# A change to a kernel

A Trainium2 kernel in raw Bass. Each change is traced through the code before it is run; then its result is given, and at the end why.

## The inputs

From the reference program:

~~~python
kernel_name = 'mk_decoder_preln_d2_seqx_r8_0bf1c4'
~~~

The reference program's inputs, by name, type and shape:

~~~text
x: float32 [2, 512, 128]
ctx_1024: float32 [2, 77, 128]
L0_attn_Wq: float32 [128, 128]
L0_attn_Wk: float32 [128, 128]
L0_attn_Wv: float32 [128, 256]
L0_attn_Wg: float32 [128, 256]
L0_attn_gk_w1: float32 [128, 16]
L0_attn_gk_w2: float32 [16, 128]
L0_attn_gk_b: float32 [128]
L0_attn_Wo: float32 [256, 128]
L0_attn_rms_w: float32 [64]
L0_xattn_in_proj_weight: float32 [384, 128]
L0_xattn_in_proj_bias: float32 [384]
L0_xattn_out_w: float32 [128, 128]
L0_xattn_out_b: float32 [128]
L0_ffn_ln1_weight: float32 [128]
L0_ffn_ln1_bias: float32 [128]
L0_ffn_ln2_weight: float32 [128]
L0_ffn_ln2_bias: float32 [128]
L0_ffn_qkv_weight: float32 [192, 128]
L0_ffn_proj_weight: float32 [128, 128]
L0_ffn_router_weight: float32 [8, 128]
L0_ffn_moe_w1: float32 [8, 128, 256]
L0_ffn_moe_w2: float32 [8, 256, 128]
L1_attn_wq: float32 [128, 1024]
L1_attn_wk: float32 [128, 1024]
L1_attn_wv: float32 [128, 1024]
L1_attn_wo: float32 [1024, 128]
L1_attn_rel_bias: float32 [32, 16]
L1_xattn_w_sim: float32 [384]
L1_xattn_b_sim: float32 [1]
L1_xattn_W_qv: float32 [512, 128]
L1_xattn_b_qv: float32 [128]
L1_ffn_W_in: float32 [128, 512]
L1_ffn_b_in: float32 [512]
L1_ffn_W_out: float32 [512, 128]
L1_ffn_b_out: float32 [128]
~~~

## The kernel

This version passes the check below. Parts that the changes do not touch are left out, as marked.

~~~python
from contextlib import ExitStack
import numpy as np
import concourse.bass as bass
from concourse import mybir
F32 = mybir.dt.float32
F16 = mybir.dt.float16
ALU = mybir.AluOpType
ACT = mybir.ActivationFunctionType
AX = mybir.AxisListType
P = 128
NT = 8
NG = 2
TG = 4
TOK = NT * P
S = TG * P
# ... lines 16 to 27 left out
XW = P + XH
KX_PIECE = 4
NKX = NG * (XH // KX_PIECE)
NE, FF = 8, 256
KVH = 4
TH, TD = 16, 64
# ... lines 34 to 40 stand in the diff
JOBS = len(PROJECTIONS)
SPLIT_JOBS = 4
JOB_BANK = 7
FIRST_BANKS = (6, 7, 4, 5, 6, 7)
JOBS_FROM = 1
STRIP = 2 * S - P
# ... lines 47 to 53 left out
COL = {n: i for i, n in enumerate(COLS)}
# ... lines 55 to 66 left out
def build(nc, x, cols, rows, wa, gk2, wb, wc, ctx_rows, cst, spread, of_head, onehot, rel_bias, w1, w2, twqkv, two, out):
    bias_dram = nc.dram_tensor("bias_rows", [TH, P, NREL], F32, kind="Internal").ap()
    stack = ExitStack()
    with stack:
# ... lines 71 to 74 left out
        bank = [stack.enter_context(nc.psum_tensor(f"bank{i}", [P, 512], F32)) for i in range(8)]
# ... lines 76 to 95 left out
        X = sb("X", [P, NT, P])
# ... lines 97 to 99 left out
        YT = sb("YT", [P, TOK])
# ... lines 101 to 112 left out
        strip = [sb(f"strip{u}", [P, 2, STRIP]) for u in range(2)]
# ... lines 114 to 119 left out
        with ExitStack() as held:
# ... lines 121 to 143 left out
            ST = gla("ST", [P, 4, DV])
# ... lines 145 to 151 left out
        with ExitStack() as held:
# ... lines 153 to 165 left out
            AT = moe("AT", [P, NT, P])
# ... lines 167 to 181 left out
        with ExitStack() as held:
# ... lines 183 to 187 left out
            TK = [t5(f"TK{u}", [P, 2, TOK], F16) for u in range(2)]
            TV = [t5(f"TV{u}", [P, NT, P]) for u in range(2)]
            SN = t5("SN", [P, RING, 2, S])
            nmx = t5("nmx", [P, RING, 2])
            psm = t5("psm", [P, RING, 2])
            rps = t5("rps", [P, RING, 2])
# ... lines 194 to 200 stand in the diff
        RH = sb("RH", [P, NG, XS])
        rowj = sb("rowj", [1, NG * XS])
        M = sb("M", [P, NT])
        AS = sb("AS", [P, NT, XS])
        asum = sb("asum", [P, NT])
        arec = sb("arec", [P, NT])
# ... lines 207 to 223 left out
        HT = sb("HT", [P, FB, TOK])
        names = """ld_x ld_cs ld_a ld_b ld_c ld_d bias_dma dve_c act_c qx_ready konst_ready
            ln_var ln_rstd ln_y ln_tp ln_yt x_done
            qk_mm h1_mm h1_ready gl_mm u_ready l_ready g_ready e_ready kp_ready qs_ready kp_tp kpt_ready vg_mm vg_ready
            a_mm am_ready kv_mm st_ready o_mm ob_ready sq_ready ss_ready sr_ready og_ready ot_mm ot_ready go_mm
            kv_x_mm kb_ready kx_ready vx_ready vs_mm vs_ready vb_ready qt_mm qt_hi qt_ready xb_ready s_mm px_sub px_ready pt_mm pt_ready xo_mm cx_ready ct_mm ct_ready co_mm
# ... lines 230 to 236 stand in the diff
        block = stack.enter_context(nc.Block())
        @block.sync
        def _(sp):
            xr = x.rearrange("(t p) d -> p t d", p=P)
            for g in range(NG):
                sp.dma_start(X[:, TG * g:TG * g + TG, :], xr[:, TG * g:TG * g + TG, :]).then_inc(sm["ld_x"], 16)
# ... lines 243 to 247 left out
            sp.dma_start(rowp[:, :], bass.AP(tensor=rows.tensor, offset=rows.offset, ap=[[0, P], [1, NROW]])).then_inc(sm["ld_b"], 16)
            for r in range(P // GV):
                sp.dma_start(rmsc[GV * r:GV * r + GV, :], bass.AP(tensor=rows.tensor, offset=rows.offset + ROW["rms"], ap=[[1, GV], [1, 1]])).then_inc(sm["ld_b"], 16)
# ... lines 251 to 260 left out
            sp.dma_start(band[:, :, :], bass.AP(tensor=bias_dram.tensor, offset=P - 1, ap=[[NREL - 1, P], [P * NREL, TH], [1, BAND]])).then_inc(sm["ld_band"], 16)
            def load_w1(e, u):
                sp.dma_start(w1s[u][:, :], w1[bass.ds(e, 1), :, :].rearrange("e p f -> p (e f)")).then_inc(sm[f"w1_ld{u}"], 16)
            def load_w2(e, u):
                sp.dma_start(w2s[u][:, :, :], w2[bass.ds(e, 1), :, :].rearrange("e (c p) d -> p (e c) d", p=P)).then_inc(sm[f"w2_ld{u}"], 16)
# ... lines 266 to 274 left out
            def pair_qkv(pair, u):
                src = twqkv.rearrange("p (n c) -> p n c", n=3)[:, :, bass.ds(pair * P, P)]
                sp.dma_start(wqkv[u][:, :, :], src).then_inc(sm[f"tw{u}"], 16)
            sp.wait_ge(sm["x_done"], 4)
            sp.dma_start(WO[:, :, :], two.rearrange("(n p) c -> p n c", p=P)).then_inc(sm["ld_wo"], 16)
            for pair in range(PAIRS):
# ... lines 281 to 293 left out
        def _(pool):
            gp = nc.gpsimd
            gp.memset(konst[:, 0:1], EPS).then_inc(sm["konst_ready"], 1)
            gp.memset(konst[:, 1:2], 1.0).then_inc(sm["konst_ready"], 1)
            gp.memset(reset[:, :], 1.0).then_inc(sm["konst_ready"], 1)
            pool.wait_ge(sm["konst_ready"], 3)
            gp.memset(reset[:, :].rearrange("p (c s) -> p c s", s=CH)[:, :, 0:1], 0.0).then_inc(sm["konst_ready"], 1)
            for tile, value in ((QX, 0.0), (AM, 0.0)):
                gp.memset(tile[:, :, :, :], value).then_inc(sm["konst_ready"], 1)
            gp.memset(ones[:, :], 1.0).then_inc(sm["konst_ready"], 1)
            pool.wait_ge(sm["ld_b"], 64)
            o = wA[:, WA["o"]:WA["o"] + 2 * P]
            gp.tensor_tensor(o, o, rmsc[:, :].to_broadcast([P, 2 * P]), ALU.mult).then_inc(sm["go_weight"], 1)
            pool.wait_ge(sm["konst_ready"], KONST)
            pool.wait_ge(sm["qs_ready"], 2)
            for h in range(GH):
                r = slice(GK * h, GK * h + GK)
                pool.wait_ge(sm["qx_ready"], GH + h)
                gp.tensor_copy(QX[r, TG:NT, h, :], QS[r, S:TOK].rearrange("p (t c) -> p t c", c=P)).then_inc(sm["qx_ready"], 1)
            pool.wait_ge(sm["qx_ready"], 2 * GH)
            def expand_keys(part, b, h):
                k = KB[:, b * XS:b * XS + XS].rearrange("p (o s) -> p o s", o=1).to_broadcast([P, KX_PIECE, XS])
                m = cs[:, CS["head16"] + h:CS["head16"] + h + KX_PIECE].rearrange("p (h o) -> p h o", o=1).to_broadcast([P, KX_PIECE, XS])
                gp.tensor_tensor(KX[:, part, b, h:h + KX_PIECE, :], k, m, ALU.mult).then_inc(sm["kx_ready"], 1)
            pool.wait_ge(sm["ld_cs"], 16)
            pool.wait_ge(sm["kb_ready"], 1)
            for part in range(2):
# ... lines 321 to 323 left out
                if part == 0:
                    gp.tensor_tensor(KH[:, :], KB[:, :], ones[:, 0:1].to_broadcast([P, NG * XS]), ALU.mult).then_inc(sm["kx_ready"], 1)
                    pool.wait_ge(sm["kx_ready"], NKX + 1)
                    gp.tensor_tensor(KB[:, :], KB[:, :], KH[:, :], ALU.subtract).then_inc(sm["kx_ready"], 1)
                    pool.wait_ge(sm["kx_ready"], NKX + 2)
            pool.wait_ge(sm["ld_d"], 48)
            for b in range(NG):
                gp.tensor_copy(VB[:, :, b, P:XW], ofh[:, :, :]).then_inc(sm["vb_ready"], 1)
            for k in range(XCH // 2):
                pool.wait_ge(sm["vs_ready"], k + 1)
                for c in (2 * k, 2 * k + 1):
                    for b in range(NG):
                        v = VB[:, c, b, 0:P].rearrange("p (h d) -> p h d", d=XD)
                        m = ofh[:, c, :].rearrange("p (h o) -> p h o", o=1).to_broadcast([P, XH, XD])
                        gp.tensor_tensor(v, v, m, ALU.mult).then_inc(sm["vb_ready"], 1)
            for g in range(NG):
# ... lines 340 to 342 left out
                gp.tensor_tensor(XB[:, t, :], X[:, t, :], b, ALU.add).then_inc(sm["xb_ready"], 1)
            def split_weights(name, e, u):
                dst, w = {"w1": (w1p[u], w1s[u][:, :]), "w2": (w2p[u], w2s[u][:, :, :].rearrange("p c d -> p (c d)"))}[name]
                pool.wait_ge(sm[f"{name}_ld{u}"], (e - u) * 8 + 16)
                gp.tensor_tensor(dst[:, 0, :], w, ones[:, 0:1].to_broadcast([P, FF]), ALU.mult).then_inc(sm[f"{name}_split"], 1)
                pool.wait_ge(sm[f"{name}_split"], e * 2 + 1)
                gp.tensor_tensor(dst[:, 1, :], w, dst[:, 0, :], ALU.subtract).then_inc(sm[f"{name}_split"], 1)
# ... lines 350 to 352 left out
            for t in range(TG):
# ... lines 354 to 356 left out
                gp.tensor_copy(a, v).then_inc(sm["at_pool"], 1)
            for g in range(NG):
                t = slice(TG * g, TG * g + TG)
                pool.wait_ge(sm["h2_ready"], g + 1)
                gp.tensor_tensor(X[:, t, :], X[:, t, :], H2[:, t, :], ALU.add).then_inc(sm["xh_ready"], 1)
# ... lines 362 to 370 left out
            def strip_part(pair, u, part):
                h, n = part // 3, part % 3
                src = band[:, bass.ds(pair * 2 + h, 1), :].rearrange("p o c -> p (o c)")
                side = (STRIP - BAND) // 2
                if n == 0:
                    ins = gp.tensor_copy(strip[u][:, h, side:side + BAND], src)
                elif n == 1:
                    ins = gp.tensor_copy(strip[u][:, h, 0:side], src[:, 0:1].to_broadcast([P, side]))
                else:
                    ins = gp.tensor_copy(strip[u][:, h, side + BAND:STRIP], src[:, BAND - 1:BAND].to_broadcast([P, side]))
                ins.then_inc(sm["strip_ready"], 1)
# ... lines 382 to 385 left out
            def split_part(i, u, part):
                w = wqkv[u][:, :, :].rearrange("p n c -> p (n c)")
                if part == 0:
                    pool.wait_ge(sm[f"tw{u}"], (i + 1) * 16)
                    gp.tensor_tensor(WP[u][:, 0, :], w, ones[:, 0:1].to_broadcast([P, 3 * P]), ALU.mult).then_inc(sm["tw_split"], 1)
                else:
                    pool.wait_ge(sm["tw_split"], (i * 2 + u) * 2 + 1)
                    gp.tensor_tensor(WP[u][:, 1, :], w, WP[u][:, 0, :], ALU.subtract).then_inc(sm["tw_split"], 1)
# ... lines 394 to 400 stand in the diff
                        if part == 0:
                            pool.wait_ge(sm["pj_mm"], (i * 2 + u + 1) * JOBS)
                        split_part(i + 1, u, part)
                for u in range(2):
                    part = 2 * (s - (ROWS * (u + 1) + 2))
                    if 0 <= part < 6 and not last:
                        if part == 0:
                            pool.wait_ge(sm["ttr_ready"], (i * BODY + ROWS * (u + 1)) * 2)
# ... lines 409 to 411 left out
            for g in range(NG):
# ... lines 413 to 415 left out
                gp.tensor_tensor(XB[:, t, :], X[:, t, :], b, ALU.add).then_inc(sm["xb_ready"], 1)
            for g in range(NG):
# ... lines 418 to 420 left out
                gp.tensor_tensor(XB[:, t, :], X[:, t, :], b, ALU.add).then_inc(sm["xb_ready"], 1)
        @block.scalar
        def _(act):
# ... lines 424 to 430 left out
            def rstd_of(n, g):
                t = slice(TG * g, TG * g + TG)
                act.wait_ge(sm["ln_var"], nth_norm(n, g))
                link(sc.activation(lnv[:, t], mv[:, t, 1], ACT.Ln, bias=eps))
                sc.activation(rstd[:, t], lnv[:, t], ACT.Exp, scale=-0.5).then_inc(sm["ln_rstd"], 1)
            def take_yt(m, g, scale=None, bias=None):
                act.wait_ge(sm["ln_tp"], 2 * m + g + 1)
                dst = YT[:, S * g:S * g + S]
                if scale is None:
                    ins = sc.copy(dst, bank[6 + g][:, :])
                else:
                    ins = sc.activation(dst, bank[6 + g][:, :], ACT.Identity, bias=bias, scale=scale)
# ... lines 443 to 449 left out
            for g in range(NG):
                act.wait_ge(sm["h1_mm"], g + 1)
                sc.copy(H1[:, S * g:S * g + S], bank[4 + g][0:LR, :]).then_inc(sm["h1_ready"], 1)
            for g in range(NG):
# ... lines 454 to 456 left out
                link(sc.activation(LA[:, c], LA[:, c], ACT.Exp, scale=-1.0))
                sc.activation(LA[:, c], LA[:, c], ACT.Ln, bias=one).then_inc(sm["l_ready"], 1)
            act.wait_ge(sm["ld_a"], 48)
            act.wait_ge(sm["vx_ready"], 1)
            sc.activation(KB[:, :], bank[7][:, 0:NG * XS], ACT.Identity, bias=col("bk")).then_inc(sm["kb_ready"], 1)
            act.wait_ge(sm["bias_mm"], 1)
            sc.copy(biasr[:, :], bank[6][0:TH, :]).then_inc(sm["bias_ready"], 1)
            act.wait_ge(sm["konst_ready"], KONST)
            for g in range(NG):
                c = slice(S * g, S * g + S)
                act.wait_ge(sm["g_ready"], g + 1)
                sc.activation(E1[:, c], GC[:, c], ACT.Exp, scale=1 / 16)
                sc.activation(E2[:, c], GC[:, c], ACT.Exp, scale=-1 / 16)
                sc.activation(ED[:, CB * g:CB * g + CB], dG[:, CB * g:CB * g + CB], ACT.Exp, scale=1 / 16)
                sc.activation(E0[:, c], G[:, c], ACT.Exp, scale=1 / 16).then_inc(sm["e_ready"], 1)
            act.wait_ge(sm["qs_ready"], 1)
            for h in range(GH):
                r = slice(GK * h, GK * h + GK)
                sc.copy(QX[r, 0:TG, h, :], QS[r, 0:S].rearrange("p (t c) -> p t c", c=P)).then_inc(sm["qx_ready"], 1)
            for g in range(NG):
                act.wait_ge(sm["kp_tp"], g + 1)
                sc.copy(KPT[:, TG * g:TG * g + TG, :], bank[4 + g][:, :].rearrange("p (t c) -> p t c", c=P)).then_inc(sm["kpt_ready"], 1)
                if g == 0:
                    act.preload_act_table_set("silu_and_others")
            def take_o(t):
                act.wait_ge(sm["o_mm"], t + 1)
                sc.activation(SQ[:, t, :], bank[4 + t % 2][:, 0:DV], ACT.Square).then_inc(sm["sq_ready"], 1)
                sc.copy(OB[:, t, :], bank[4 + t % 2][:, 0:DV]).then_inc(sm["ob_ready"], 1)
            for t in range(NT):
# ... lines 486 to 488 left out
                sc.copy(V[:, t, :], bank[6 + t % 2][:, 0:DV])
                sc.activation(SG[:, t, :], bank[6 + t % 2][:, DV:2 * DV], ACT.Silu).then_inc(sm["vg_ready"], 1)
            act.preload_act_table_set("natural_log_exp_and_others")
            def rms_of(g):
                c = slice(TG * GH * g, TG * GH * (g + 1))
                act.wait_ge(sm["ss_ready"], g + 1)
                link(sc.activation(SL[:, c], SS[:, c], ACT.Ln, bias=eps, scale=1 / GV))
                sc.activation(SR[:, c], SL[:, c], ACT.Exp, scale=-0.5).then_inc(sm["sr_ready"], 1)
# ... lines 497 to 506 left out
            for k in range(XCH // 2):
                act.wait_ge(sm["vs_mm"], k + 1)
                sc.copy(VB[:, 2 * k:2 * k + 2, :, 0:P], bank[(4, 5)[k % 2]][:, :].rearrange("p (c b d) -> p c b d", c=2, b=NG)).then_inc(sm["vs_ready"], 1)
# ... lines 510 to 518 left out
            for g in range(NG):
                act.wait_ge(sm["qt_mm"], g + 1)
                sc.activation(QT[:, 0, S * g:S * g + S], bank[3][:, :], ACT.Identity, bias=col("bq")).then_inc(sm["qt_hi"], 1)
            def ctx_out(i):
                act.wait_ge(sm["ct_mm"], i + 1)
                sc.copy(CT[:, i % 2, :], bank[6][:, 0:P]).then_inc(sm["ct_ready"], 1)
            for i in range(NT):
                act.wait_ge(sm["px_sub"], i + 1)
                sc.activation(PX[:, i % 2, :, :], PX[:, i % 2, :, :], ACT.Exp, scale=XD ** -0.5).then_inc(sm["px_ready"], 1)
                if i == NT - 1:
                    rstd_of(2, 0)
                for j, n in enumerate((4, 4, 2)):
# ... lines 531 to 535 left out
                    sc.copy(PT[:, i % 2, 4 * j:4 * j + n, :], bank[(3, 4, 3)[j]][:, 0:P * n].rearrange("p (c q) -> p c q", q=P)).then_inc(sm["pt_ready"], 1)
            rstd_of(3, 0)
            ctx_out(NT - 1)
            def take_qkv(i):
                act.wait_ge(sm["qkv_mm"], i + 1)
                a = P if i < TG else 0
                sc.copy(QKV[:, i, a:192], bank[i % 4][:, a:192]).then_inc(sm["qkv_ready"], 1)
            def take_att(g):
                act.wait_ge(sm["att_mm"], g + 1)
                sc.copy(ATT[:, S * g:S * g + S], bank[4 + g][:, :]).then_inc(sm["att_ready"], 1)
# ... lines 546 to 555 left out
            sc.activation(SC[:, :, :, :], SC[:, :, :, :], ACT.Exp, scale=XD ** -0.5).then_inc(sm["se_ready"], 1)
# ... lines 557 to 561 left out
            for g in range(NG):
                c = slice(S * g, S * g + S)
                act.wait_ge(sm["ln_yt"], 6 + g + 1)
                sc.copy(YM[:, 0, c], YT[:, c]).then_inc(sm["ym_hi"], 1)
            act.wait_ge(sm["lg_ready"], 1)
            sc.activation(lg[:, :, :], lg[:, :, :], ACT.Exp).then_inc(sm["le_ready"], 1)
            act.sem_inc(sm["gel_ready"], 4)
            with act.Fori(0, NE // 2) as i:
                for u in range(2):
                    n = (i * 2 + u) * 4
                    act.wait_ge(sm["eo_mm"], (i * 2 + u) * 2 - 2 + 4)
                    def high(j):
                        act.wait_ge(sm["gel_ready"], n + j + 1 + 4)
                        fb, half = j // 2, j % 2
                        sc.copy(HID[u][:, 0, fb, S * half:S * half + S], HF[:, j, :]).then_inc(sm["hid_hi"], 1)
# ... lines 577 to 585 left out
            sc.copy(WIN[:, :], bank[2][:, :]).then_inc(sm["win_ready"], 1)
            for g in range(NG):
                rstd_of(5, g)
            for g in range(NG):
                act.wait_ge(sm["ln_tp"], 2 * 4 + g + 1)
                sc.copy(YP[:, 0, S * g:S * g + S], bank[6 + g][:, :]).then_inc(sm["ym_hi"], 1)
            def high_part(pair, j, u, b=JOB_BANK):
                kind, g = PROJECTIONS[j]
                act.wait_ge(sm["pj_mm"], pair * JOBS + j + 1)
                if kind == "v":
                    ins = sc.copy(TV[u][:, TG * g:TG * g + TG, :], bank[b][:, :].rearrange("p (t c) -> p t c", c=P))
                else:
                    ins = sc.copy((TQ if kind == "q" else TK)[u][:, 0, S * g:S * g + S], bank[b][:, :])
                ins.then_inc(sm["pj_hi"], 1)
# ... lines 600 to 627 stand in the diff
            act.wait_ge(sm["rj_mm"], 1)
            sc.activation(rowj[:, :], bank[0][0:1, 0:NG * XS], ACT.Identity, bias=row("b_sim", 1, 1)).then_inc(sm["rj_ready"], 1)
            rstd_of(6, 1)
            for g in range(NG):
                take_yt(5, g)
            for g in range(NG):
                act.wait_ge(sm["as_sub"], g + 1)
                a = AS[:, TG * g:TG * g + TG, :]
                sc.activation(a, a, ACT.Exp).then_inc(sm["as_exp"], 1)
            act.wait_ge(sm["nm_ready"], 1)
            for g in range(NG):
                sc.activation(eb[:, TG * g:TG * g + TG], M[:, TG * g:TG * g + TG], ACT.Exp, bias=nmb[:, g:g + 1]).then_inc(sm["eb_ready"], 1)
            for g in range(NG):
                act.wait_ge(sm["ast_mm"], g + 1)
                sc.copy(AST[:, g, :], bank[(2, 6)[g]][0:XS, :]).then_inc(sm["ast_ready"], 1)
            for g in range(NG):
                act.wait_ge(sm["hq_mm"], g + 1)
                sc.copy(HQ[:, S * g:S * g + S], bank[g][:, :]).then_inc(sm["hq_copied"], 1)
# ... lines 646 to 649 left out
            for g in range(NG):
                for j in range(FB):
                    n = 4 * g + j
                    act.wait_ge(sm["hm_mm"], n + 1)
                    sc.activation(HT[:, j, S * g:S * g + S], bank[n % 4][:, :], ACT.Gelu, bias=col(f"bin{j}"),
                                  scale=sgel[:, j:j + 1]).then_inc(sm["ht_ready"], 1)
        @block.tensor
        def _(pe):
# ... lines 658 to 660 left out
            def keep_busy(b, n):
                for _ in range(n):
# ... lines 663 to 680 left out
            for g in range(NG):
                pe.wait_ge(sm["ln_yt"], g + 1)
                mm(bank[4 + g][0:LR, :], wA_("gk1", LR), YT[:, S * g:S * g + S], start=True, stop=True).then_inc(sm["h1_mm"], 1)
# ... lines 684 to 691 left out
            for g in range(NG):
                c = slice(S * g, S * g + S)
                mm(bank[g][:, :], wA_("q", P), YT[:, c], start=True, stop=True)
                mm(bank[2 + g][:, :], wA_("k", P), YT[:, c], start=True, stop=True).then_inc(sm["qk_mm"], 1)
# ... lines 696 to 701 left out
            for t in range(2):
                mm(bank[6 + t][:, :], YT[:, P * t:P * t + P], wA_("vg", 2 * DV), start=True, stop=True).then_inc(sm["vg_mm"], 1)
# ... lines 704 to 748 left out
            def gla_vg(t):
                pe.wait_ge(sm["vg_ready"], t - 1)
                mm(bank[6 + t % 2][:, :], YT[:, P * t:P * t + P], wA_("vg", 2 * DV), start=True, stop=True).then_inc(sm["vg_mm"], 1)
# ... lines 752 to 791 left out
            def queries(g):
# ... lines 793 to 795 left out
                mm(bank[3][:, :], wB_("in", P), YT[:, S * g:S * g + S], start=True, stop=True).then_inc(sm["qt_mm"], 1)
# ... lines 797 to 851 left out
            def qkv(g):
                pe.wait_ge(sm["ln_yt"], 4 + g + 1)
                for i in range(TG * g, TG * g + TG):
# ... lines 855 to 857 left out
                    mm(bank[i % 4][:, a:192], YT[:, P * i:P * i + P], wB_("qkv", 192 - a, a), start=True, stop=True).then_inc(sm["qkv_mm"], 1)
# ... lines 859 to 883 left out
            for i in range(NT):
                if i % TG == 0:
                    pe.wait_ge(sm["ln_yt"], 6 + i // TG + 1)
                ins = mm(bank[2][:, NE * i:NE * i + NE], YT[:, P * i:P * i + P], wB_("router", NE), start=True, stop=True)
# ... lines 888 to 890 left out
            pe.sem_inc(sm["eo_mm"], 4)
            def hidden(e, u):
                pe.wait_ge(sm["w1_split"], e * 2 + 2)
                for j in range(4):
                    fb, half = j // 2, j % 2
                    pe.wait_ge(sm["gel_ready"], e * 4 + j + 1)
                    for k, (x_part, w_part) in enumerate(PRODUCTS):
# ... lines 898 to 900 left out
            def expert_out(e, u):
                pe.wait_ge(sm["w2_split"], e * 2 + 2)
                pe.wait_ge(sm["hid_lo"], e * 4 + 4 + 4)
                for half in range(2):
                    pe.wait_ge(sm["acc_ready"], e * 2 + half + 1)
                    for t in range(TG):
                        for k, (h_part, w_part) in enumerate(PRODUCTS):
# ... lines 908 to 925 left out
            def project(j, u, b=JOB_BANK):
                kind, g = PROJECTIONS[j]
                o = bank[b]
                if kind == "v":
                    for t in range(TG):
                        tok = P * (TG * g + t)
                        for k, (x_part, w_part) in enumerate(PRODUCTS):
                            ins = mm(o[:, P * t:P * t + P], YP[:, x_part, tok:tok + P], WP[u][:, w_part, 2 * P:3 * P], start=(k == 0), stop=(k == 2))
                else:
                    w = P * "qk".index(kind)
# ... lines 936 to 951 stand in the diff
                        pe.wait_ge(sm["pj_ready"], (i * 2 + s // ROWS) * SPLIT_JOBS + 2 * b + 2)
                    if s >= 2:
                        pe.wait_ge(sm["ttr_ready"], (n - 1) * 2)
                    pe.wait_ge(sm["ln_yt"], 10)
                    for k, (q_part, k_part) in enumerate(PRODUCTS):
                        for h in range(2):
                            r = slice(TD * h, TD * h + TD)
                            ins = mm(bank[2 * (s % 2) + h][:, :], TQ[u][r, q_part, S * b + P * qt:S * b + P * qt + P],
                                     TK[u][r, k_part, S * b:S * b + S], start=(k == 0), stop=(k == 2))
                            if k == 2:
                                ins.then_inc(sm["ts_mm"], 1)
                    if s == 0:
                        for j in range(SPLIT_JOBS, JOBS):
                            pe.wait_ge(sm["pj_ready"], j - SPLIT_JOBS + 1)
                            project(j, 0, FIRST_BANKS[j])
                job = t5_job(s, last)
                if job:
                    j, u, ahead = job
                    pair = i * 2 + ahead
                    if j == 0:
                        pe.wait_ge(sm["tw_split"], (pair + 1) * 2)
                        pe.wait_ge(sm["pj_hi"], pair * JOBS)
                    elif j <= SPLIT_JOBS:
                        pe.wait_ge(sm["pj_ready"], pair * SPLIT_JOBS + j)
                    else:
                        pe.wait_ge(sm["pj_hi"], pair * JOBS + j)
                    project(j, u)
                if on(s, 2, last):
                    r = s - 2
                    if s == 2:
                        pe.wait_ge(sm["pj_ready"], SPLIT_JOBS)
                    for h in range(2):
                        pe.wait_ge(sm["exp_ready"], (n - 2) * 2 + h + 1)
                        if s >= 3:
                            pe.wait_ge(sm[("pta_ready", "ptb_ready")[h]], n - 2)
# ... lines 987 to 1015 stand in the diff
            pe.wait_ge(sm["rj_ready"], 1)
            for g in range(NG):
                rj = rowj[:, XS * g:XS * g + XS].rearrange("p (o s) -> p o s", o=1).to_broadcast([1, TG, XS])
                mm(bank[g][:, 0:TG * XS], ones[0:1, :], rj, start=True, stop=False, skip_group_check=True)
            pe.wait_ge(sm["rh_ready"], 1)
            for g in range(NG):
                pe.wait_ge(sm["ln_yt"], 10 + g + 1)
                for t in range(TG):
                    i = TG * g + t
                    ins = mm(bank[g][:, XS * t:XS * t + XS], YT[:, P * i:P * i + P], RH[:, g, :],
# ... lines 1026 to 1049 left out
            for g in range(NG):
# ... lines 1051 to 1053 left out
                for t in range(TG):
                    i = TG * g + t
                    o = bank[6 + g][:, P * t:P * t + P]
                    mm(o, YT[:, P * i:P * i + P], W0[:, g, :], start=True, stop=False)
# ... lines 1058 to 1094 left out
        def _(dve):
# ... lines 1096 to 1108 left out
            def norm_rows(n, g, src, dst):
# ... lines 1110 to 1129 left out
            for g in range(NG):
                dve.wait_ge(sm["gl_mm"], g + 1)
                vv.tensor_scalar(U[:, S * g:S * g + S], bank[4 + g][:, :], col("gk_b"), None, ALU.add).then_inc(sm["u_ready"], 1)
# ... lines 1133 to 1136 left out
            vv.tensor_tensor(VX[:, :, :], bank[7][0:XS, 2 * P:4 * P].rearrange("p (b d) -> p b d", b=NG), bv, ALU.add).then_inc(sm["vx_ready"], 1)
# ... lines 1138 to 1168 left out
            def gla_state(i):
                for r in range(2):
# ... lines 1171 to 1177 left out
                    dst = ST[:, (c + 1) % 4, :]
# ... lines 1179 to 1187 left out
            def head_sums(g):
                dve.wait_ge(sm["sq_ready"], TG * g + TG)
                vv.tensor_reduce(SS[:, TG * GH * g:TG * GH * (g + 1)], SQ[:, TG * g:TG * g + TG, :].rearrange("p t (h d) -> p (t h) d", d=GV),
                                 AX.X, ALU.add).then_inc(sm["ss_ready"], 1)
# ... lines 1192 to 1256 left out
            def query_low(g):
                dve.wait_ge(sm["qt_hi"], g + 1)
                c = slice(S * g, S * g + S)
                vv.scalar_tensor_tensor(QT[:, 1, c], bank[3][:, :], col("bq"), QT[:, 0, c], ALU.add, ALU.subtract).then_inc(sm["qt_ready"], 1)
# ... lines 1261 to 1297 left out
            link(vv.tensor_reduce(SC[:, :, :, :].rearrange("p s j h -> p (s j h)"), PR[:, :, :, :].rearrange("p s j (h d) -> p (s j h) d", d=XD), AX.X, ALU.add))
# ... lines 1299 to 1303 left out
            link(vv.tensor_tensor(SM[:, :, :], SC[:, 0, :, :], SC[:, 1, :, :], ALU.add))
            link(vv.reciprocal(SM[:, :, :], SM[:, :, :]))
# ... lines 1306 to 1308 left out
            for s in range(2):
                for j in range(TG):
                    v = QKV[:, TG * s + j, 160:192].rearrange("p (g o d) -> p g o d", o=1, d=XD).to_broadcast([P, KVH, XH // KVH, XD])
                    dst = AT[:, TG + j, :] if s == 0 else A1[:, j, :]
                    p = SC[:, s, j, :].rearrange("p (g r o) -> p g r o", g=KVH, o=1).to_broadcast([P, KVH, XH // KVH, XD])
                    ins = vv.tensor_tensor(dst.rearrange("p (g r d) -> p g r d", g=KVH, d=XD), v, p, ALU.mult)
            link(ins)
            vv.tensor_tensor(AT[:, TG:NT, :], AT[:, TG:NT, :], A1[:, :, :], ALU.add).then_inc(sm["at_ready"], 1)
            def expert_input(g):
                t = slice(TG * g, TG * g + TG)
                dve.wait_ge(sm["pr_mm"], g + 1)
                vv.tensor_tensor(H2[:, t, :], bank[g][:, :].rearrange("p (t c) -> p t c", c=P), Y[:, t, :], ALU.add).then_inc(sm["h2_ready"], 1)
                dve.wait_ge(sm["h2_ready"], g + 1)
            norm(4, H2, Z, expert_input)
            for g in range(NG):
                c = slice(S * g, S * g + S)
                dve.wait_ge(sm["ym_hi"], g + 1)
                vv.tensor_tensor(YM[:, 1, c], YT[:, c], YM[:, 0, c], ALU.subtract).then_inc(sm["ym_ready"], 1)
            dve.sem_inc(sm["hid_lo"], 4)
# ... lines 1328 to 1339 left out
            link(vv.tensor_reduce(gs[:, :], lg[:, :, :], AX.X, ALU.add))
            link(vv.reciprocal(gs[:, :], gs[:, :]))
# ... lines 1342 to 1350 left out
            link(vv.tensor_tensor(cmpg[:, :, :, :], cmpg[:, :, :, :], cmpe[:, :, :, :], ALU.add))
            link(vv.tensor_reduce(rank[:, :, :].rearrange("p t e -> p (t e)"), cmpg[:, :, :, :].rearrange("p t a b -> p (t a) b"), AX.X, ALU.add))
            link(vv.scalar_tensor_tensor(gate[:, :, :].rearrange("p e t -> p t e"), rank[:, :, :], 2.0, lg[:, :, :], ALU.is_lt, ALU.mult))
            dve.wait_ge(sm["xh_ready"], 2)
            dve.sem_inc(sm["acc_ready"], 2)
            def gated_sum(e, u, halves=(0, 1)):
                for half in halves:
                    dve.wait_ge(sm["eo_mm"], e * 2 + half + 1 + 4)
                    dve.wait_ge(sm["acc_ready"], e * 2 + half + 1)
                    for t in range(TG):
                        n = TG * half + t
                        ins = vv.scalar_tensor_tensor(X[:, n, :], bank[5 + half][:, P * t:P * t + P],
                                                      gate[:, e, n:n + 1], X[:, n, :], ALU.mult, ALU.add)
# ... lines 1364 to 1372 left out
            dve.sem_inc(sm["x_done"], 1)
# ... lines 1374 to 1376 left out
            dve.sem_inc(sm["x_done"], 1)
# ... lines 1378 to 1385 left out
            def low_part(pair, j, u, b=JOB_BANK):
                kind, g = PROJECTIONS[j]
                dve.wait_ge(sm["pj_hi"], pair * JOBS + j + 1)
                hi, lo = ((TQ if kind == "q" else TK)[u][:, n, S * g:S * g + S] for n in range(2))
                vv.tensor_tensor(lo, bank[b][:, :], hi, ALU.subtract).then_inc(sm["pj_ready"], 1)
# ... lines 1391 to 1444 stand in the diff
                ins = vv.tensor_scalar(RH[:, g, :], wB[:, WB["ctxT"] + XS * g:WB["ctxT"] + XS * g + XS], col("ws3"), col("ws1"), ALU.mult, ALU.add)
            ins.then_inc(sm["rh_ready"], 1)
            dve.wait_ge(sm["x_done"], 6 + 2)
            norm_stats(6, 1, X)
            norm_rows(6, 1, X, Y)
# ... lines 1450 to 1463 left out
            link(vv.tensor_reduce(asum[:, :], AS[:, :, :], AX.X, ALU.add))
            link(vv.reciprocal(arec[:, :], asum[:, :]))
# ... lines 1466 to 1470 left out
            def context_times_norm(g):
# ... lines 1472 to 1474 left out
                vv.tensor_tensor(HP[:, c], bank[g][:, :], YT[:, c], ALU.mult).then_inc(sm["hq_ready"], 1)
            context_times_norm(0)
            dve.wait_ge(sm["hb_mm"], 1)
            link(vv.tensor_reduce(bs[:, :], bank[3][:, 16:16 + NT].rearrange("p (g t) -> p g t", t=TG), AX.X, ALU.add))
            link(vv.reciprocal(bs[:, :], bs[:, :]))
            link(vv.tensor_tensor(hb[:, :], bank[3][:, 8:8 + NG], bs[:, :], ALU.mult))
            for g in range(NG):
                qv = WB["qv"]
                vv.scalar_tensor_tensor(W0[:, g, :], wB[:, qv + 3 * P:qv + 4 * P], hb[:, g:g + 1], wB[:, qv:qv + P], ALU.mult, ALU.add).then_inc(sm["w0_ready"], 1)
# ... lines 1484 to 1490 left out
            def steps(n, b):
# ... lines 1492 to 1495 left out
                link(vv.reciprocal(scx[:, n:n + 1], bank[b + 1][:, 0:1]))
# ... lines 1497 to 1502 left out
            for g in range(NG):
                t = slice(TG * g, TG * g + TG)
                link(vv.tensor_scalar(Z[:, t, :], Y[:, t, :], scx[:, 0:1], MAGIC, ALU.mult, ALU.add))
# ... lines 1506 to 1516 left out
            for k in range(2 * NG):
                h = HT[:, :, 2 * P * k:2 * P * k + 2 * P]
                link(vv.tensor_scalar(h, h, scx[:, 1:2], MAGIC, ALU.mult, ALU.add))
# ... lines 1520 to 1526 left out
def where(r):
    r = r % BODY
    return r // ROWS, r // TG % NG, r % TG
def on(s, lag, last):
    return s >= lag and (s - lag < BODY or not last)
def t5_steps(engine, step):
    for s in range(LAG):
        step(0, s, s, False)
    with engine.Fori(0, PAIRS // 2 - 1) as i:
        for s in range(LAG, LAG + BODY):
            step(i, i * BODY + s, s, False)
    i = PAIRS // 2 - 1
    for s in range(LAG, LAG + BODY):
        step(i, i * BODY + s, s, True)
def t5_job(s, last):
    j, ahead = s % ROWS - JOBS_FROM, s // ROWS + 1
# ... lines 1543 to 1552 stand in the diff
    return (rel > 0) * 16 + np.where(d < 8, d, large)
def constants():
    p = np.arange(P)[:, None]
    before = np.arange(NE)[None, :] < np.arange(NE)[:, None]
    cst = np.zeros((P, NCS), np.float32)
    cst[:, CS["ident"]:CS["ident"] + P] = np.eye(P)
# ... lines 1559 to 1610 left out
~~~

## The check

Each version is built for the chip and then run in the instruction-level simulator with its race detector on. The run must end, and the outputs must be finite and agree with the reference within bounds. A version can fail by a data race, a semaphore race, a deadlock, NaN or inf, wrong values, a read of memory that it has not written, or a refusal by the build. The simulator fills memory that was never written with NaN and refuses most reads of bytes that still belong to an earlier tile. The race detector takes semaphore waits and drains, with what follows from them, as order. Queue order serves between TensorE's matmuls and transposes, except in the row-tile case below; on another engine it does not order a compute instruction's write after an earlier compute instruction's read, whatever the distance. It also counts as data races, when nothing orders them, two engines on one PSUM bank and 32-partition quadrant, reads included; two matmuls from different row tiles of one tiling mode into one bank and quadrant; and two Pool instructions in which different Q7 cores both read or both write the same 16 partitions, the cores being counted from each operand's start partition. A wait on an engine's compute instruction covers its earlier compute instructions. Most reads of SBUF or PSUM bytes last written under another tensor's name are refused, padding included.

## Change 1, to the kernel above

~~~diff
--- before.py
+++ after.py
@@ -34,7 +34,7 @@
 PAIRS = TH // 2
 ROWS = NT
 BODY = 2 * ROWS
-LAG = 5
+LAG = 6
 RING = 4
 NORM_STEP = BODY + 2
 PROJECTIONS = [("q", 0), ("k", 0), ("q", 1), ("k", 1), ("v", 0), ("v", 1)]
@@ -194,7 +194,7 @@
             PTO = t5("PTO", [P, 2, S])
             PTE = Z[:, :, :].rearrange("p (h t) c -> p h (t c)", h=2)
             CTX = t5("CTX", [P, PAIRS, TOK])
-            rpb = YT[:, 0:P]
+            RAW = YT[:, :].rearrange("p (r c) -> p r c", c=2 * P)
             WO = XB
             def probs_t(r, h):
                 return (PTE, PTO)[r % 2][:, h, :]
@@ -230,7 +230,7 @@
             qkv_mm qkv_ready sc_ready se_ready at_pool at_ready att_mm att_ready pr_mm h2_ready rt_mm lg_ready le_ready xh_ready
             ym_hi ym_ready w1_split w2_split w1_ld0 w1_ld1 w2_ld0 w2_ld1 hid_mm gel_ready hid_hi hid_lo eo_mm acc_ready
             bias_mm bias_ready tw0 tw1 tw_split ld_wo ld_band strip_ready go_weight
-            pj_mm pj_hi pj_ready ts_mm ttr_ready ttr_turn exp_ready rps_ready rb_ready tt_mm pta_ready ptb_ready tpv_mm ctt_ready wo_mm to_ready
+            pj_mm pj_hi pj_ready ts_mm ttr_ready ttr_turn exp_ready rps_ready raw_ready tt_mm pta_ready ptb_ready tpv_mm ctt_ready wo_mm to_ready
             rh_ready rj_mm rj_ready bs_mm m_ready as_sub as_exp as_ready ast_mm ast_ready hq_mm hq_copied hq_ready mt_mm mrow_ready mb_mm nm_ready eb_ready hb_mm w0_ready f_mm
             wq_ready wqt_mm win_ready ax_ready ax_mm am_one ab_mm sc_x_ready zq_ready zt_mm zt_ready hm_mm ht_ready hq2_ready fo_mm st_out""".split()
         sm = {n: sem(n) for n in names}
@@ -394,7 +394,16 @@
             for u in range(2):
                 for part in range(2):
                     split_part(0, u, part)
+            pool.sem_inc(sm["ctt_ready"], RING)
             def t5_step(i, n, s, last):
+                if on(s, 5, last):
+                    r = s - 5
+                    u, b, qt = where(r)
+                    raw = RAW[:, r % RING, :]
+                    c = P * (TG * b + qt)
+                    dst = CTX[:, bass.ds(i * 2 + r // ROWS, 1), c:c + P].rearrange("p o c -> p (o c)")
+                    pool.wait_ge(sm["raw_ready"], n - 4)
+                    gp.tensor_tensor(dst, raw[:, 0:P], raw[:, P:2 * P], ALU.mult).then_inc(sm["ctt_ready"], 1)
                 for u in range(2):
                     part = s - (LAG + 2 * u)
                     if part in (0, 1) and not last:
@@ -600,28 +609,26 @@
             for j in range(JOBS):
                 high_part(0, j, 0, FIRST_BANKS[j])
             def t5_step(i, n, s, last):
+                def exponential(h):
+                    r = s - 1
+                    act.wait_ge(sm["ttr_ready"], (n - 1) * 2 + h + 1)
+                    p = SN[:, r % RING, h, :]
+                    sc.activation(p, p, ACT.Exp, bias=nmx[:, r % RING, h:h + 1], scale=-1.0,
+                                  accum_out=psm[:, r % RING, h:h + 1]).then_inc(sm["exp_ready"], 1)
+                if on(s, 3, last):
+                    r = s - 3
+                    act.wait_ge(sm["tt_mm"], (n - 3) * 2 + 1)
+                    if s >= 5:
+                        act.wait_ge(sm["tpv_mm"], n - 4)
+                    sc.copy(probs_t(r, 0), bank[4][:, :]).then_inc(sm["pta_ready"], 1)
                 if on(s, 1, last):
-                    r = s - 1
-                    for h in range(2):
-                        act.wait_ge(sm["ttr_ready"], (n - 1) * 2 + h + 1)
-                        p = SN[:, r % RING, h, :]
-                        sc.activation(p, p, ACT.Exp, bias=nmx[:, r % RING, h:h + 1], scale=-1.0,
-                                      accum_out=psm[:, r % RING, h:h + 1]).then_inc(sm["exp_ready"], 1)
-                if on(s, 4, last):
-                    act.wait_ge(sm["tpv_mm"], n - 3)
-                    if s >= 5:
-                        act.wait_ge(sm["ctt_ready"], n - 4)
-                    sc.copy(rpb[:, :], bank[6][:, P:2 * P]).then_inc(sm["rb_ready"], 1)
-                if on(s, 2, last):
-                    r = s - 2
-                    if s >= 4:
-                        act.wait_ge(sm["tpv_mm"], n - 3)
-                    act.wait_ge(sm["tt_mm"], (n - 2) * 2 + 1)
-                    sc.copy(probs_t(r, 0), bank[4][:, :]).then_inc(sm["pta_ready"], 1)
+                    exponential(0)
                 job = t5_job(s, last)
                 if job:
                     j, u, ahead = job
                     high_part(i * 2 + ahead, j, u)
+                if on(s, 1, last):
+                    exponential(1)
                 if last and s == NORM_STEP + 1:
                     rstd_of(6, 0)
             t5_steps(act, t5_step)
@@ -936,16 +943,24 @@
                     for k, (x_part, w_part) in enumerate(PRODUCTS):
                         ins = mm(o[:, :], WP[u][:, w_part, w:w + P], YP[:, x_part, S * g:S * g + S], start=(k == 0), stop=(k == 2))
                 ins.then_inc(sm["pj_mm"], 1)
-            def out_tile(tile, pairs, done):
-                pe.wait_ge(sm["ctt_ready"], pairs[-1] * ROWS + tile + 1)
-                pe.wait_ge(sm["to_ready"], done)
-                for p in pairs:
-                    ins = mm(bank[JOB_BANK][:, 0:P], CTX[:, p, P * tile:P * tile + P], WO[:, p, :], start=(p == pairs[0]), stop=(p == pairs[-1]))
+            def out_tile(tile):
+                pe.wait_ge(sm["ctt_ready"], RING + (PAIRS - 1) * ROWS + tile + 1)
+                if tile == 0:
+                    pe.wait_ge(sm["ld_wo"], 16)
+                    pe.wait_ge(sm["pj_hi"], PAIRS * JOBS)
+                elif tile == 2:
+                    pe.wait_ge(sm["ttr_ready"], PAIRS * ROWS * 2)
+                else:
+                    pe.wait_ge(sm["to_ready"], max(tile - 1, 1))
+                for p in range(PAIRS):
+                    ins = mm(bank[out_bank(tile)][:, 0:P], CTX[:, p, P * tile:P * tile + P], WO[:, p, :], start=(p == 0), stop=(p == PAIRS - 1))
                 ins.then_inc(sm["wo_mm"], 1)
             pe.wait_ge(sm["tw_split"], 2)
             for j in range(SPLIT_JOBS):
                 project(j, 0, FIRST_BANKS[j])
             def t5_step(i, n, s, last):
+                if last and 0 <= s - ROWS - LAG < NT:
+                    out_tile(s - ROWS - LAG)
                 if on(s, 0, last):
                     u, b, qt = where(s)
                     if qt == 0:
@@ -987,29 +1002,24 @@
                         for kt in range(TG):
                             ins = tr(bank[4 + h][:, P * kt:P * kt + P], SN[:, r % RING, h, P * kt:P * kt + P])
                         ins.then_inc(sm["tt_mm"], 1)
-                if on(s, 3, last):
-                    r = s - 3
+                if on(s, 4, last):
+                    r = s - 4
                     u, b, qt = where(r)
                     if qt == 0:
                         pe.wait_ge(sm["pj_hi"], (i * 2 + r // ROWS) * JOBS + SPLIT_JOBS + b + 1)
-                    if s >= 4:
-                        pe.wait_ge(sm["ctt_ready"], n - 3)
-                    pe.wait_ge(sm["rps_ready"], n - 2)
+                    if s >= 5:
+                        pe.wait_ge(sm["raw_ready"], n - 4)
+                    pe.wait_ge(sm["rps_ready"], n - 3)
                     for h in range(2):
                         mm(bank[6][TD * h:TD * h + TD, P:2 * P], rps[:, r % RING, h:h + 1].to_broadcast([P, TD]), ident, start=True, stop=True)
-                    pe.wait_ge(sm["pta_ready"], n - 2)
-                    pe.wait_ge(sm["ptb_ready"], n - 2)
+                    pe.wait_ge(sm["pta_ready"], n - 3)
+                    pe.wait_ge(sm["ptb_ready"], n - 3)
                     for kt in range(TG):
                         for h in range(2):
                             d = slice(TD * h, TD * h + TD)
                             ins = mm(bank[6][d, 0:P], TV[u][:, TG * b + kt, d], probs_t(r, h)[:, P * kt:P * kt + P],
                                      start=(kt == 0), stop=(kt == TG - 1))
                     ins.then_inc(sm["tpv_mm"], 1)
-                for done, tile, pairs in out_tiles(s, last):
-                    if done == 0:
-                        pe.wait_ge(sm["ld_wo"], 16)
-                        pe.wait_ge(sm["pj_hi"], PAIRS * JOBS)
-                    out_tile(tile, pairs, done)
             t5_steps(pe, t5_step)
             mm(bank[0][0:1, 0:NG * XS], col("ws2"), wB_("ctxT", NG * XS), start=True, stop=True).then_inc(sm["rj_mm"], 1)
             norm_t(6, 5, Y, 2, 19)
@@ -1391,54 +1401,54 @@
             for j in range(SPLIT_JOBS):
                 low_part(0, j, 0, FIRST_BANKS[j])
             def t5_step(i, n, s, last):
+                r1 = s - 1
+                u1, _, qt = where(r1)
+                c1 = P * (TG - 1 - qt)
                 if on(s, 1, last):
-                    if (s - 1) % ROWS == 0:
-                        dve.wait_ge(sm["strip_ready"], (i * 2 + (s - 1) // ROWS + 1) * 6)
+                    if r1 % ROWS == 0:
+                        dve.wait_ge(sm["strip_ready"], (i * 2 + r1 // ROWS + 1) * 6)
                     if s >= 5:
                         dve.wait_ge(sm["tt_mm"], (n - 4) * 2)
                     dve.wait_ge(sm["ts_mm"], n * 2)
                     dve.sem_inc(sm["ttr_turn"], 1)
-                for h in range(2):
-                    if on(s, 1, last):
-                        r = s - 1
-                        u, b, qt = where(r)
-                        c = P * (TG - 1 - qt)
-                        vv.tensor_tensor_reduce(out=SN[:, r % RING, h, :], in0=bank[2 * (r % 2) + h][:, :], in1=strip[u][:, h, c:c + S], scale=-1.0,
-                                                scalar=3.0e38, op0=ALU.add, op1=ALU.min,
-                                                accum_out=nmx[:, r % RING, h:h + 1]).then_inc(sm["ttr_ready"], 1)
-                    if h == 0 and on(s, 2, last):
-                        r = s - 2
-                        dve.wait_ge(sm["exp_ready"], (n - 1) * 2)
-                        vv.reciprocal(rps[:, r % RING, :], psm[:, r % RING, :]).then_inc(sm["rps_ready"], 1)
-                if on(s, 4, last):
-                    r = s - 4
-                    u, b, qt = where(r)
-                    dve.wait_ge(sm["rb_ready"], n - 3)
-                    c = P * (TG * b + qt)
-                    dst = CTX[:, bass.ds(i * 2 + r // ROWS, 1), c:c + P].rearrange("p o c -> p (o c)")
-                    vv.tensor_tensor(dst, bank[6][:, 0:P], rpb[:, :], ALU.mult).then_inc(sm["ctt_ready"], 1)
+                    vv.tensor_tensor_reduce(out=SN[:, r1 % RING, 0, :], in0=bank[2 * (r1 % 2)][:, :], in1=strip[u1][:, 0, c1:c1 + S], scale=-1.0,
+                                            scalar=3.0e38, op0=ALU.add, op1=ALU.min,
+                                            accum_out=nmx[:, r1 % RING, 0:1]).then_inc(sm["ttr_ready"], 1)
+                if on(s, 3, last):
+                    r = s - 3
+                    dve.wait_ge(sm["tt_mm"], (n - 2) * 2)
+                    if s >= 5:
+                        dve.wait_ge(sm["tpv_mm"], n - 4)
+                    vv.tensor_copy(probs_t(r, 1), bank[5][:, :]).then_inc(sm["ptb_ready"], 1)
+                if on(s, 5, last):
+                    r = s - 5
+                    dve.wait_ge(sm["tpv_mm"], n - 4)
+                    dve.wait_ge(sm["ctt_ready"], n - 4)
+                    vv.tensor_copy(RAW[:, r % RING, :], bank[6][:, 0:2 * P]).then_inc(sm["raw_ready"], 1)
+                if on(s, 1, last):
+                    vv.tensor_tensor_reduce(out=SN[:, r1 % RING, 1, :], in0=bank[2 * (r1 % 2) + 1][:, :], in1=strip[u1][:, 1, c1:c1 + S], scale=-1.0,
+                                            scalar=3.0e38, op0=ALU.add, op1=ALU.min,
+                                            accum_out=nmx[:, r1 % RING, 1:2]).then_inc(sm["ttr_ready"], 1)
                 if on(s, 2, last):
                     r = s - 2
-                    if s >= 4:
-                        dve.wait_ge(sm["tpv_mm"], n - 3)
-                    dve.wait_ge(sm["tt_mm"], (n - 1) * 2)
-                    vv.tensor_copy(probs_t(r, 1), bank[5][:, :]).then_inc(sm["ptb_ready"], 1)
+                    dve.wait_ge(sm["exp_ready"], (n - 1) * 2)
+                    vv.reciprocal(rps[:, r % RING, :], psm[:, r % RING, :]).then_inc(sm["rps_ready"], 1)
                 job = t5_job(s, last)
                 if job:
                     j, u, ahead = job
                     if j < SPLIT_JOBS:
                         low_part(i * 2 + ahead, j, u)
-                for done, tile, pairs in out_tiles(s, last):
-                    dve.wait_ge(sm["wo_mm"], done + 1)
-                    dve.wait_ge(sm["to_ready"], done)
-                    vv.tensor_tensor(X[:, tile, :], bank[JOB_BANK][:, 0:P], X[:, tile, :], ALU.add).then_inc(sm["to_ready"], 1)
+                tile = s - ROWS - LAG
+                if last and 0 <= tile < NT:
+                    dve.wait_ge(sm["wo_mm"], tile + 1)
+                    vv.tensor_tensor(X[:, tile, :], bank[out_bank(tile)][:, 0:P], X[:, tile, :], ALU.add).then_inc(sm["to_ready"], 1)
                 if last and s == NORM_STEP:
-                    dve.wait_ge(sm["to_ready"], 12)
+                    dve.wait_ge(sm["to_ready"], 4)
                     norm_stats(6, 0, X)
                 if last and s == NORM_STEP + 2:
                     norm_rows(6, 0, X, Y)
             t5_steps(dve, t5_step)
-            dve.wait_ge(sm["to_ready"], 2 * NT)
+            dve.wait_ge(sm["to_ready"], NT)
             dve.sem_inc(sm["x_done"], 2)
             dve.wait_ge(sm["ld_b"], 64)
             for g in range(NG):
@@ -1543,10 +1553,8 @@
     if 0 <= j < JOBS and not (last and ahead > 1):
         return j, ahead % 2, ahead
     return None
-def out_tiles(s, last):
-    order = [(s_, tile, pairs) for s_ in range(ROWS, BODY + LAG)
-             for tile, pairs in ((s_ - ROWS, range(PAIRS - 1)), (s_ - ROWS - LAG, range(PAIRS - 1, PAIRS))) if 0 <= tile < NT]
-    return [(done, tile, pairs) for done, (s_, tile, pairs) in enumerate(order) if s_ == s and last]
+def out_bank(tile):
+    return JOB_BANK if tile < 2 or tile % 2 else 0
 def rel_bucket(rel):
     d = np.abs(rel)
     large = 8 + sum((d * d >= 64 * 2 ** k).astype(np.int64) for k in range(1, 8))
~~~

### Trace

1. The hunks in order.
 - `LAG` 5→6: the prologue covers s 0..5, the bodies s 6..21.
 - `rpb` becomes `RAW`, a 4×256 view of YT. `rb_ready` becomes `raw_ready`.
 - Pool adds 4 to `ctt_ready`, then multiplies RAW halves into CTX at lag 5.
 - ACT: `probs_t(r,0)` moves to lag 3, the exps are split around `high_part`, and the bank 6 copy is gone.
 - PE `out_tile`: one 8-pair group per tile, in `out_bank(tile)`, at s = 14..21 of the last body, first in the step. The context matmuls move to lag 4.
 - DVE: ttr h0, the `probs_t(r,1)` copy at lag 3, the bank 6 → RAW copy at lag 5, ttr h1, the reciprocal, the low part, then the output add. `to_ready` counts become 4 and 8.
 - `out_bank`: 7,7,0,7,0,7,0,7.

2. Step arithmetic. PAIRS = 8, so i = 0..3 and n runs 0..69. Body i ends at s=21 and the next starts at n = 16(i+1)+6, with no gap. Jobs: s=1..5 (j 0..4) in the prologue, s=6 gives j=5, s=9..14 give pair 2i+2, and s=17..21 give j 0..4 of pair 2i+3. The next body's s=6 gives its j=5. In the last body only s=6 remains, pair 7. The counts are continuous.

3. Pool splits. For u=0 they fall at s=6,7 and for u=1 at s=8,9. The s=8 wait is `pj_mm >= (2i+2)*6`, met by the s=6 job. PE's j=0 at s=9 needs tw_split 4i+6, which is 4 initial + 4i + 2. Strip parts at s=10..12 and 18..20 precede their uses at s=17 and the next body's s=9. Pool at step 7 waits for raw_ready 3, a DVE step 7 product, so PE step 9 closes no cycle.

4. RAW ring. Does row R overwrite a slot still being read? DVE waits `ctt_ready >= n-4` = R+1. Pool's count after row R-4 is 4+(R-4)+1 = R+1. Row 0 waits for 1, and the initial 4 meets it. The only incrementer is Pool. Pool reads after `raw_ready >= n-4` = R+1. Both operands and the destination are SBUF, legal for Pool, and CTX takes a dynamic pair slice: r=16 at s=21 gives pair 2i+2. Closed.

5. YT columns 128..1023 are newly used. The printed earlier readers are the ACT `ym_hi` copies, the DVE YM subtraction and the router matmuls. DVE waited for `ym_hi`; its RAW write waits for `tpv_mm`, which covers the earlier PE instructions. The next YT writer, `take_yt(5, g)`, waits on PE transposes issued after `out_tile(7)`, which waited for ctt_ready 68, the last RAW read. Closed by that wait.

6. Bank 6. PE writes row n-4 after `raw_ready >= n-4`, meaning row n-5 is copied out. DVE copies row n-5 after `tpv_mm >= n-4`. For row 0, `pj_hi >= 5` covers the projection in bank 6. ACT no longer touches it inside the loop. Closed.

7. Probability buffers and banks 4, 5. The row n-3 copy waits for tt_mm of that row and `tpv_mm >= n-4`, so row n-5, which shares the parity buffer, has been consumed. PE's transpose of row n-2 waits for pta/ptb `>= n-2`, so row n-3 is out. At s=3 and 4 there is no earlier tenant.

8. SN, nmx, psm, rps. ttr of row 4 waits for tt_mm 2, row 0. psm of row R is rewritten after a ttr wait that covers the reciprocal of R-4. rps of R=4 is written at DVE step 6 after `tpv_mm >= 2`, and its old reader was row 0. Closed.

9. Deadlock at a middle step n. ACT needs tt of row n-3 (PE step n-1), ttr h0 of row n-1, and the job of PE step n. PE reaches that job with ttr of rows up to n-2 only. DVE's reciprocal needs exps of ACT step n-1. PE's lag 2 then takes the pta/ptb of step n, and lag 4 takes raw row n-5 of DVE step n, which needs tpv of PE step n-1. No cycle.

10. Output tiles. Tile k runs at PE step 14+k and needs Pool's row 8+k, from Pool step 13+k. Tile 0 in bank 7 waits for pj_hi 48. The last low part there was waited for before job 4. Tile 1 waits for to_ready 1. Tile 2, bank 0, waits for ttr_ready 128. DVE reaches that at step 16 on PE step 15 products, so there is no cycle. Tiles 3..7 wait for to_ready 2,3,4,5,6, each one the read of the tile two earlier, which had the same bank. Inside the loop the reuse is sound.

11. What follows the loop on PE? The printed context is
`t5_steps(pe, t5_step)` and then directly `mm(bank[0][0:1, 0:NG * XS], col("ws2"), ...)`. `out_bank(6)` is 0, so bank 0 holds tile 6. Its reader is DVE at step 20: `vv.tensor_tensor(X[:, tile, :], bank[out_bank(tile)][:, 0:P], ...)`, which raises to_ready to 7. Does PE wait for 7 before that matmul?

12. PE waits after tile 6's matmuls: at s=20, `on(20,4)` is false (16 is not below 16) and there is no job. At s=21, `out_tile(7)` waits for ctt_ready 4+56+8 = 68 and `to_ready >= max(6,1)` = 6. The value 6 means tile 5 is read. Does ctt_ready 68 imply tile 6's read? Row 63 needs raw_ready 64, incremented by the DVE lag-5 copy in step 20. That copy stands before the output add of tile 6 in the same DVE step, so the signal does not cover the add. Nothing else precedes the rj matmul.

13. Hence the rj matmul writes partition 0, columns from 0, of bank 0, while DVE's read of bank 0 columns 0..127 on all partitions is unordered with it. The bytes overlap, and so do bank and quadrant. The Trainium skill's PSUM page says that a TensorE write and a VectorE read of one bank and quadrant at once raise PSUM_COLLISION and calls for a semaphore guard by bank. Before the change every output tile was in bank 7, so this matmul met no such reader.

14. Remaining places. NORM_STEP 18 waits for to_ready 4, reached by tile 3 at step 17. `rstd_of` at 19 and `norm_rows` at 20 lie within 21. The final `to_ready >= 8` matches eight adds.

15. Rings, counts and step order hold. The one fault is the missing order between tile 6's DVE read and the following bank 0 matmul. It is absent on every schedule, so the race detector is expected to report it.

Verdict before the run: it fails with a data race (chance of passing: 4 in 100).

### Result

The version failed with a data race.

~~~text
PsumBankConflict: PSUM bank conflict (core 0): DVE READ(bank0) and the earlier PE WRITE(bank0) both use PSUM bank 0, partitions 0-31, and nothing orders them: the earlier instruction is PE instruction #2887 and engine DVE is only synchronized with PE instructions through #2878.
Prior Instruction I-4200 :  PE Matmult out=[dt.float32@bank0_set:[[512, 1], [1, 154]]] in=[dt.float32@wB_set+512:[[1506, 128], [1, 154]], dt.float32@colp_set+8:[[14, 128], [1, 1]]] start_tensor_calc=True stop_tensor_calc=True tile_size=(128, 32) tile_position=(0, 0)  update:S[rj_mm]++1
Current Instruction I-5826 : DVE TensorTensor wait:S[wo_mm]>=7 out=[dt.float32@X_set+768:[[1024, 128], [1, 128]]] in=[dt.float32@bank0_set:[[512, 128], [1, 128]], dt.float32@X_set+768:[[1024, 128], [1, 128]]] op=AluOpType.add  update:S[to_ready]++1
~~~

## Trying a fix

Steps 11 to 13 found it: I-4200, updating `rj_mm`, is PE's bank 0 write, and I-5826, waiting for `wo_mm` 7, is tile 6's DVE add. PE must wait for `to_ready`; `NT` covers tile 7's bank 7 read as well.

~~~diff
--- before.py
+++ after.py
@@ -1022,4 +1022,5 @@
                     ins.then_inc(sm["tpv_mm"], 1)
             t5_steps(pe, t5_step)
+            pe.wait_ge(sm["to_ready"], NT)
             mm(bank[0][0:1, 0:NG * XS], col("ws2"), wB_("ctxT", NG * XS), start=True, stop=True).then_inc(sm["rj_mm"], 1)
             norm_t(6, 5, Y, 2, 19)
~~~

DVE makes exactly eight `to_ready` increments, one per output add, so the wait puts every add before the bank 0 matmul. The eighth needs only `wo_mm` 8, which PE has already issued, and DVE's steps 20 and 21 do not need `rj_mm`, so no cycle forms. The remaining risk is a second fault after the loop, where `norm_t` and later bank uses rest partly on left-out lines. Chance of passing: 88 in 100.

The patched version passed the check.

The patched version passed the check, so the run bears out the missing wait; it was not run on a chip. The wait cures the bank 0 fault and keeps the rest of the change. It asks for one count more than needed: `NT - 1` would cover tile 6. It therefore gives up the possible overlap of the `rj_mm` matmul with tile 7's add in bank 7. No other printed place needs mending.

## Why change 1 failed

The deciding rule is that two engines may not use one PSUM bank and quadrant unordered. The check and the Trainium skill's PSUM page both state it. Before the change, bank 0's last reader in the loop was the score read of row 62, and PE waited for the exponential that follows it (`exp_ready`) before transposing that row.

A chip is exposed too: if the two accesses meet, a collision error and mostly wrong data in DVE's read; if the matmul writes first, tile 6's sums in partition 0 are lost. Whether the timing would produce it was not run.

The trace in hindsight. Steps 11 to 13 decided it and hold. The patched version keeps the rings, step order and every count of the change, the `ttr_ready` wait of step 10 included. Its pass settles the doubts of steps 3 to 10 and 14 for the simulator. Step 5 rested partly on the left-out body of `norm_t`, and on unprinted lines for other uses of YT. Its list of printed earlier readers is incomplete: PE matmuls such as those with `wA_("gk1", LR)` and in `qkv` read YT before, and the `tpv_mm` wait covers them too. The last sentence of step 7 is true only of the loop's rows: `PTE` is a view of Z, which `norm(4, H2, Z, expert_input)` uses before the loop.

To carry over. When a loop's last results move to another PSUM bank, compare the final wait of the writing engine with the count raised by each bank's last reader, and then look at the next use of the same bank and quadrant by another engine after the loop, which must be ordered after that read, directly or through other waits. A signal that the reader's engine gives before that read does not cover it.
